# A change to a kernel

A Trainium2 kernel in raw Bass. Each change is traced through the code before it is run; then its result is given, and at the end why.

## The inputs

The reference program's inputs, by name, type and shape:

~~~text
L0_attn_x: float32 [8, 256, 256]
L0_attn_Wq: float32 [256, 2048]
L0_attn_bq: float32 [2048]
L0_attn_Wk: float32 [256, 2048]
L0_attn_bk: float32 [2048]
L0_attn_Wv: float32 [256, 2048]
L0_attn_bv: float32 [2048]
L0_attn_Wo: float32 [2048, 256]
L0_attn_bo: float32 [256]
L0_ffn_router: float32 [256, 8]
L0_ffn_w_up_gate: float32 [8, 256, 352]
L0_ffn_w_down: float32 [8, 176, 256]
L0_ffn_shared_w_up_gate: float32 [256, 1408]
L0_ffn_shared_w_down: float32 [704, 256]
~~~

## The kernel

This version passes the check below. Parts that the changes do not touch are left out, as marked.

~~~python
from contextlib import ExitStack
import concourse.bass as bass
from concourse import mybir
P = 128
F32 = mybir.dt.float32
F32R = mybir.dt.float32r
BF16 = mybir.dt.bfloat16
U32 = mybir.dt.uint32
ALU = mybir.AluOpType
ACT = mybir.ActivationFunctionType
AX_X = mybir.AxisListType.X
LN_EPS = 1e-5
MASKED = -3.0e38
CHUNK = 512
CT = CHUNK // P
CAP_FACTOR = 1.25
TOP_K = 2
D_HEAD = 128
class Split:
    def __init__(self, ctx, nc, name, shape):
        self.hi = ctx.enter_context(nc.sbuf_tensor(name + "_hi", shape, F32R))
        self.lo = ctx.enter_context(nc.sbuf_tensor(name + "_lo", shape, F32R))
def matmul3(nc, out, stationary, moving, first, last, **kw):
    (s_hi, s_lo), (m_hi, m_lo) = stationary, moving
    nc.tensor.matmul(out, s_hi, m_hi, start=first, stop=False, **kw)
    nc.tensor.matmul(out, s_hi, m_lo, start=False, stop=False, **kw)
    return nc.tensor.matmul(out, s_lo, m_hi, start=False, stop=last, **kw)
def pair(split, *at):
    return split.hi[at], split.lo[at]
def sub_rounded(eng, out_lo, full, hi):
    return eng.tensor_tensor(out_lo, full, hi.bitcast(F32), ALU.subtract)
# ... lines 32 to 34 left out
def hold(eng, sem, value):
    eng.wait_ge(sem, value)
    eng.nop(nofuse=True)
class Consts:
    def __init__(self, ctx, nc, n_experts):
        sb = lambda name, shape, dt: ctx.enter_context(nc.sbuf_tensor(name, shape, dt))
        self.ident = sb("ident", [P, P], F32)
        self.ident_bf = sb("ident_bf", [P, P], BF16)
        self.before = sb("before", [P, P], BF16)
# ... lines 44 to 49 left out
    def build(self, pool, sem):
        E = self.expert_id.shape[1]
# ... lines 52 to 83 left out
class LayerNorm:
    def __init__(self, ctx, sems, nc, tag, D):
        sb = lambda name, shape: ctx.enter_context(nc.sbuf_tensor(tag + name, shape, F32))
# ... lines 87 to 91 left out
        sem = lambda name: sems.new(tag + name)
# ... lines 93 to 99 left out
    def vector(self, dve, X, c, u):
# ... lines 101 to 108 left out
        dve.tensor_scalar(self.var_eps[:], self.mean_var[:, :, 1], LN_EPS, None,
                          ALU.add).then_inc(self.s_step, 1)
# ... lines 111 to 120 left out
    def transpose(self, nc, pe, consts, ps, c, u):
        pe.wait_ge(self.s_xn, c + 1)
        for k in range(self.KD):
            for a in range(CT):
                at = (4 + 2 * u + k) * CHUNK + a * P
                ins = nc.tensor.transpose(ps[:, at:at + P], self.xn[u][:, a, k * P:(k + 1) * P], consts.ident[:])
            ins.then_inc(self.s_tp, 1)
    def split_hi(self, nc, act, XT, ps, c, u):
        for k in range(self.KD):
            act.wait_ge(self.s_tp, 1 + 2 * c + k + 1)
            b = (4 + 2 * u + k) * CHUNK
            nc.scalar.activation(XT.hi[:, k, bass.ds(c * CHUNK, CHUNK)], ps[:, b:b + CHUNK], ACT.Copy).then_inc(self.s_hi, 1)
    def split_lo(self, nc, dve, XT, ps, c, u):
        for k in range(self.KD):
            dve.wait_ge(self.s_hi, 2 * c + k + 1)
            b = (4 + 2 * u + k) * CHUNK
            cols = bass.ds(c * CHUNK, CHUNK)
            sub_rounded(nc.vector, XT.lo[:, k, cols], ps[:, b:b + CHUNK], XT.hi[:, k, cols]).then_inc(self.s_lo, 1)
def ffn_block(sems, nc, tag, ps, C, X, w, x_in, out, xbuf, ybuf, fill_xbuf):
    D, E = w["router"].shape
    I = w["w_down"].shape[1]
    J = w["shared_w_down"].shape[0]
# ... lines 143 to 145 left out
    KD = D // P
# ... lines 147 to 153 left out
    HALF = CAP // 2
    NOSLOT = 4 * E * CAP
    UPS = 2 * NJ - 1
    with ExitStack() as ctx:
        sb = lambda name, shape, dt=F32: ctx.enter_context(nc.sbuf_tensor(tag + name, shape, dt))
        sem = lambda name: sems.new(tag + name)
        ln = LayerNorm(ctx, sems, nc, tag, D)
# ... lines 161 to 223 left out
        s_exp, s_cw = sem("gap_exp"), sem("combine_w")
# ... lines 225 to 228 left out
        bank = lambda b, n=CHUNK, p=P: ps[0:p, b * CHUNK:b * CHUNK + n]
# ... lines 230 to 245 left out
        def act_silu(act, n):
            for q in range(NJ):
# ... lines 248 to 250 left out
                nc.scalar.activation(SG[0:m, q % 2, :], bank(2 * (q % 2), p=m), ACT.Silu).then_inc(s_sg, 1)
# ... lines 252 to 271 left out
        def pe_down(pe, n):
            pe.wait_ge(s_hlo, 1 + NJ * (n + 1))
            pe.wait_ge(s_hhi, 1 + NJ * (n + 1))
            for a in range(CT):
                pe.wait_ge(s_y, 1 + CT * n + max(a - 1, 0))
                o = bank(4 + a % 2, D)
                for q in range(NJ):
                    m = jrows(q)
                    cols = slice(q * CHUNK + a * P, q * CHUNK + (a + 1) * P)
# ... lines 281 to 283 left out
        def dve_y(dve, n, c):
            for a in range(CT):
                dve.wait_ge(s_dn, 1 + CT * n + a + 1)
                x = X[:, bass.ds(c * CT + a, 1), :]
                nc.vector.scalar_tensor_tensor(out=x, in0=bank(4 + a % 2, D),
                                               scalar=0.5, in1=x, op0=ALU.mult, op1=ALU.add).then_inc(s_y, 1)
        block = ctx.enter_context(nc.Block())
        @block.sync
        def _(sp):
# ... lines 293 to 299 left out
            for k in range(KD):
                for z in range(2):
                    src = w["shared_w_up_gate"][k * P:(k + 1) * P, z * J:(z + 1) * J]
                    sp.dma_start(raw_up[:, k, 0:2 * P * JF].rearrange("p (j z n) -> p j z n", z=2, n=P)[:, :, z, :],
                                 src[:, 0:P * JF].rearrange("p (j n) -> p j n", n=P)).then_inc(s_wu_raw, 16)
                    sp.dma_start(raw_up[:, k, 2 * P * JF + z * JR:2 * P * JF + (z + 1) * JR],
                                 src[:, P * JF:J]).then_inc(s_wu_raw, 16)
# ... lines 307 to 309 left out
            if fill_xbuf:
# ... lines 311 to 313 left out
                for z in range(2):
                    sp.dma_start(xbuf[z * half * P:(z + 1) * half * P, :].rearrange("(p r) d -> p r d", p=P),
                                 C.zeros[:, None, :].broadcast_to([P, half, D])).then_inc(s_fill, 16)
            def load_up(e):
                src = w["w_up_gate"][bass.ds(e, 1), :, :].rearrange("a (k p) n -> p (a k) n", p=P)
                for dst, at, n in ((0, 0, P), (P, I, P), (2 * P, P, IR), (2 * P + 64, I + P, IR)):
                    sp.dma_start(raw_wu[:, :, dst:dst + n], src[:, :, at:at + n]).then_inc(s_ewu, 16)
            def load_down(e):
                src = w["w_down"][bass.ds(e, 1), :, :].rearrange("a i d -> (a i) d")
                sp.dma_start(raw_wd[:, 0, :], src[0:P, :]).then_inc(s_ewd, 16)
                sp.dma_start(raw_wd[0:IR, 1, :], src[P:I, :]).then_inc(s_ewd, 16)
            def load_rows(e):
                sp.dma_start(XE[:], xbuf[bass.ds(e * CAP, CAP), :].rearrange("(s p) d -> p s d", p=P)).then_inc(s_xe, 16)
            def store_rows(e):
                sp.wait_ge(s_eo, 1 + ST * (e + 1))
                sp.dma_start(ybuf[bass.ds(e * CAP, CAP), :].rearrange("(s p) d -> p s d", p=P), OE[:]).then_inc(s_ybuf, 16)
# ... lines 330 to 359 left out
        def _(pool):
# ... lines 361 to 385 left out
            def expert(e):
                for z in range(4):
# ... lines 388 to 391 left out
                    cols = slice((z // 2) * HALF, (z // 2 + 1) * HALF)
                    nc.gpsimd.tensor_copy(EH[0][z % 2][0:m, cols], HF[0:m, z % 2, 0:HALF]).then_inc(s_ehhi, 1)
# ... lines 394 to 398 left out
            def gather(j, r):
# ... lines 400 to 403 left out
                nc.gpsimd.tensor_copy(GS[:, s, :], GIX[:, bass.ds(c, 1), r % CT::CT]).then_inc(s_gix, 1)
# ... lines 405 to 419 left out
        def _(act):
# ... lines 421 to 429 left out
            with act.Fori(0, NCH // 2) as i:
                for u in range(2):
                    ln.split_hi(nc, act, XT, ps, 2 * i + u, u)
                for u in range(2):
                    act.wait_ge(s_ltp, 2 * i + u + 1)
                    nc.scalar.activation(LT[:, u, :], bank(4 + u, p=64), ACT.Copy).then_inc(s_lt, 1)
                act_silu(act, i)
            act.wait_ge(s_slot, 1 + 5 * NCH)
            nc.scalar.activation(GAP[:], GAP[:], ACT.Exp).then_inc(s_exp, 1)
# ... lines 439 to 446 left out
            def rows(e):
                for g, (s0, ns) in enumerate(TG):
                    act.wait_ge(s_etp, 3 * e + g + 1)
                    src = bank(4 + g, ns * D).rearrange("p (s k t) -> p k s t", k=KD, t=P)
                    dst = XET.hi[:, :, s0 * P:(s0 + ns) * P].rearrange("p k (s t) -> p k s t", t=P)
                    split_hi(dst, src).then_inc(s_ext_hi, 1)
            def silus(e):
                for z in range(4):
# ... lines 455 to 457 left out
                    nc.scalar.activation(SG[0:m, z % 2, 0:HALF], bank((0, 2, 3, 1)[z], HALF, m), ACT.Silu).then_inc(s_esg, 1)
            def outs(e):
                act.wait_ge(s_oe_free, 1 + e)
                for s in range(ST):
                    act.wait_ge(s_edn, 1 + ST * e + s + 1)
                    nc.scalar.activation(OE[:, s, :], bank(7 - 4 * (s % 2), D), ACT.Copy).then_inc(s_eo, 1)
# ... lines 464 to 477 left out
        def _(dve):
# ... lines 479 to 486 left out
            sub_rounded(nc.vector, RT[:, :, 32:32 + E], raw_r[:], RT[:, :, 0:E]).then_inc(s_rt, 1)
            dve.wait_ge(s_su_hi, KD)
            for k in range(KD):
                sub_rounded(nc.vector, SU.lo[:, k, :], raw_up[:, k, :], SU.hi[:, k, :]).then_inc(s_su_lo, 1)
            dve.wait_ge(s_sd_hi, 2)
            sub_rounded(nc.vector, SD.lo[:, 0:JF, :], raw_dn[:, 0:JF, :], SD.hi[:, 0:JF, :]).then_inc(s_sd_lo, 1)
            sub_rounded(nc.vector, SD.lo[0:JR, JF, :], raw_dn[0:JR, JF, :], SD.hi[0:JR, JF, :]).then_inc(s_sd_lo, 1)
            if x_in is not None:
                dve.wait_ge(s_x, 16 * NCH)
            def rank(c, u):
# ... lines 497 to 516 left out
                nc.vector.tensor_tensor(M[u][:], OH[u][:, 0:CT, :], OH[u][:, CT:2 * CT, :], ALU.add).then_inc(s_chosen, 1)
                dve.wait_ge(s_chosen, c + 1)
                nc.vector.tensor_reduce(MS[:], M[u][:].rearrange("p a e -> p e a"), AX_X, ALU.add).then_inc(s_rank, 1)
            def slots(c, u):
# ... lines 521 to 526 left out
                nc.vector.tensor_reduce(PK[:], POS[:], AX_X, ALU.add).then_inc(s_slot, 1)
# ... lines 528 to 530 left out
                nc.vector.scalar_tensor_tensor(out=SLOT[:], in0=PK[:], scalar=float(CAP - 1), in1=BASE[u][:],
                                               op0=ALU.min, op1=ALU.add).then_inc(s_slot, 1)
                dve.wait_ge(s_slot, 1 + 5 * c + 3)
                nc.vector.tensor_copy(GIX[:, bass.ds(c, 1), :], SLOT[:]).then_inc(s_slot, 1)
                nc.vector.tensor_tensor(SCI[u][:], SLOT[:], OVER[:], ALU.add).then_inc(s_slot, 1)
            with dve.Fori(0, NCH // 2) as i:
# ... lines 537 to 542 left out
                for u in range(2):
                    rank(2 * i + u, u)
                    if u == 0:
                        dve.wait_ge(s_rank, 6 * (2 * i) + 6)
                        dve.wait_ge(s_pos, 1 + 2 * i)
                        nc.vector.tensor_tensor(CARRY[1][:], CARRY[0][:], MS[:], ALU.add).then_inc(s_carry, 1)
# ... lines 549 to 555 left out
                nc.vector.tensor_tensor(CARRY[0][:], CARRY[1][:], MS[:], ALU.add).then_inc(s_carry, 1)
# ... lines 557 to 559 left out
            dve.wait_ge(s_exp, 1)
            nc.vector.tensor_scalar(inv, gap, 1.0, None, ALU.add).then_inc(s_cw, 1)
            dve.wait_ge(s_cw, 1)
            nc.vector.reciprocal(inv, inv).then_inc(s_cw, 1)
# ... lines 564 to 571 left out
            def weights_up(e):
                dve.wait_ge(s_ewu_hi, e + 1)
                sub_rounded(nc.vector, WU.lo[:], raw_wu[:], WU.hi[:]).then_inc(s_ewu_lo, 1)
            def weights_down(e):
                dve.wait_ge(s_ewd_hi, e + 1)
                sub_rounded(nc.vector, WD.lo[:], raw_wd[:], WD.hi[:]).then_inc(s_ewd_lo, 1)
            def rows(e):
                for g, (s0, ns) in enumerate(TG):
                    dve.wait_ge(s_ext_hi, 3 * e + g + 1)
                    for k in range(KD):
                        src = bank(4 + g, ns * D).rearrange("p (s k t) -> p k s t", k=KD, t=P)[:, k]
                        cols = slice(s0 * P, (s0 + ns) * P)
                        hi = XET.hi[:, k, cols].rearrange("p (s t) -> p s t", t=P)
                        ins = sub_rounded(nc.vector, XET.lo[:, k, cols].rearrange("p (s t) -> p s t", t=P), src, hi)
                    ins.then_inc(s_ext_lo, 1)
            def prod(e, z):
# ... lines 588 to 593 left out
                nc.vector.tensor_tensor(HF[0:m, z % 2, 0:HALF], SG[0:m, z % 2, 0:HALF],
                                        ps[p0:p0 + m, b * CHUNK:b * CHUNK + HALF], ALU.mult).then_inc(s_eprod, 1)
            def h_lo(e, z):
                m = P if z % 2 == 0 else IR
                cols = slice((z // 2) * HALF, (z // 2 + 1) * HALF)
                dve.wait_ge(s_ehhi, 1 + 4 * e + z + 1)
                sub_rounded(nc.vector, EH[1][z % 2][0:m, cols], HF[0:m, z % 2, 0:HALF],
                            EH[0][z % 2][0:m, cols]).then_inc(s_ehlo, 1)
# ... lines 602 to 616 left out
            def combine(j, r):
                t, s = (NT // 2) * j + r, r % 4
                c = (NCH // 2) * j + r // CT
                x = X[:, bass.ds(t, 1), :]
                dve.wait_ge(s_gat[s], 32 * (2 * j + r // 4 + 1))
                dve.wait_ge(s_y, 1 + CT * (NCH // 2 + j))
                for k in range(TOP_K):
                    dve.wait_ge(s_comb, 1 + 2 * t + k)
                    nc.vector.scalar_tensor_tensor(out=x, in0=G[:, s, k, :], scalar=CW[:, bass.ds(c, 1), k * CT + r % CT],
                                                   in1=x, op0=ALU.mult, op1=ALU.add).then_inc(s_comb, 1)
# ... lines 627 to 639 left out
        def _(pe):
# ... lines 641 to 644 left out
            with pe.Fori(0, NCH // 2) as i:
                pe.wait_ge(s_y, 1 + CT * i)
                ln.transpose(nc, pe, C, ps, 2 * i, 0)
                pe.wait_ge(s_slot, 1 + 5 * 2 * i)
                ln.transpose(nc, pe, C, ps, 2 * i + 1, 1)
                for u in range(2):
                    c = 2 * i + u
                    pe.wait_ge(ln.s_lo, 2 * c + 2)
                    for k in range(KD):
                        for z, m in enumerate((XT.hi, XT.lo)):
                            ins = nc.tensor.matmul(bank(4 + u, p=64), RT[:, k, :], m[:, k, bass.ds(c * CHUNK, CHUNK)],
                                                   start=(k == 0 and z == 0), stop=(k == KD - 1 and z == 1))
                    ins.then_inc(s_ltp, 1)
                for u in range(2):
                    pe.wait_ge(s_lt, 2 * i + u + 1)
                    for a in range(CT):
                        at = 6 * CHUNK + (u * CT + a) * E
                        ins = nc.tensor.matmul(ps[:, at:at + E], LT[:, u, a * P:(a + 1) * P], C.fold[:], start=True, stop=True)
# ... lines 663 to 665 left out
                for u in range(2):
# ... lines 667 to 669 left out
                    for a in range(CT):
                        at = 7 * CHUNK + (u * CT + a) * E
                        o = ps[:, at:at + E]
                        nc.tensor.matmul(o, C.before[:], M[u][:, a, :], start=True, stop=False)
                        for b in range(a):
                            nc.tensor.matmul(o, C.ones[:], M[u][:, b, :], start=False, stop=False)
                        ins = nc.tensor.matmul(o, C.ones[:], CARRY[u][:], start=False, stop=True)
# ... lines 677 to 679 left out
            def transposes(e):
                pe.wait_ge(s_xe, 16 * (e + 1))
                pe.wait_ge(s_ext_lo, 1 + 3 * e)
                for g, (s0, ns) in enumerate(TG):
                    for s in range(ns):
                        for k in range(KD):
                            at = (4 + g) * CHUNK + s * D + k * P
                            ins = nc.tensor.transpose(ps[:, at:at + P], XE[:, s0 + s, k * P:(k + 1) * P], C.ident[:])
                    ins.then_inc(s_etp, 1)
            def up(e):
                pe.wait_ge(s_ewu_lo, e + 1)
                pe.wait_ge(s_ext_lo, 1 + 3 * e + 3)
                for z, (col, m, b) in enumerate([(0, P, 0), (P, P, 1), (2 * P, 64 + IR, 2),
# ... lines 693 to 697 left out
                    for k in range(KD):
                        ins = matmul3(nc, bank(b, HALF, m), pair(WU, slice(None), k, slice(col, col + m)),
                                      pair(XET, slice(None), k, slice(h * HALF, (h + 1) * HALF)), k == 0, k == KD - 1)
                    ins.then_inc(s_eup, 1)
            def down(e):
                pe.wait_ge(s_ewd_lo, e + 1)
                pe.wait_ge(s_ehlo, 1 + 4 * e + 4)
                for s in range(ST):
                    pe.wait_ge(s_eo, 1 + ST * e + max(s - 1, 0))
                    o = bank(7 - 4 * (s % 2), D)
                    for i, m in enumerate((P, IR)):
                        ins = matmul3(nc, o, (EH[0][i][0:m, s * P:(s + 1) * P], EH[1][i][0:m, s * P:(s + 1) * P]),
                                      pair(WD, slice(0, m), i), i == 0, i == 1)
# ... lines 711 to 725 left out
def attention_block(sems, nc, tag, ps, C, X, io):
    T, D = X.shape[1] * P, X.shape[2]
    HD = io["L0_attn_Wq"].shape[1]
    NB, S = io["L0_attn_x"].shape[0:2]
    NH = HD // D_HEAD
    KD = D // P
    HG = 4
    NG = NH // HG
    NPAIR = NB // 2
    NIT = NG * NPAIR
    GW = HG * D_HEAD
    NCH = T // CHUNK
    SCALE = 1.0 / float(D_HEAD) ** 0.5
    assert 2 * S == CHUNK == GW and S == 2 * P and KD == 2 and NCH == NPAIR and D == 2 * P
    with ExitStack() as ctx:
        sb = lambda name, shape, dt=F32: ctx.enter_context(nc.sbuf_tensor(tag + name, shape, dt))
        sem = lambda name: sems.new(tag + name)
        ln = LayerNorm(ctx, sems, nc, tag, D)
        XT = Split(ctx, nc, tag + "xT", [P, KD, T])
        XV = Split(ctx, nc, tag + "xT_pair", [P, KD, CHUNK])
        RK = sb("raw_k", [P, HG, KD, D_HEAD])
# ... lines 747 to 749 left out
        WQ = Split(ctx, nc, tag + "wq", [P, KD, HD])
        WK = Split(ctx, nc, tag + "wk", [P, HG, KD, D_HEAD])
        WV = Split(ctx, nc, tag + "wv", [P, KD, GW])
        WO = Split(ctx, nc, tag + "wo", [P, HG, D])
        BIAS = sb("bias", [P, 3, NH])
        BROW = sb("bias_rows", [3 * NH, P])
        BO = sb("bo", [P, D])
        Q = Split(ctx, nc, tag + "q", [P, 2, HG * S])
# ... lines 758 to 770 stand in the diff
        s_wq_hi, s_wq_lo = sem("wq_hi"), sem("wq_lo")
        s_rv, s_ro = sem("raw_v_in"), sem("raw_o_in")
        s_wk, s_wv, s_wo = sem("wk"), sem("wv"), sem("wo")
        s_bo = sem("bo_added")
        s_xv = sem("xv_in")
        s_sc = sem("scores")
        s_mx, s_nm = sem("max"), sem("neg_max")
        s_exp = sem("exp")
        s_rs = sem("rsum")
# ... lines 780 to 802 stand in the diff
        @block.sync
        def _(sp):
            def load_k(g, j):
                sp.dma_start(RK[:, j, :, :], io["L0_attn_Wk"][:, bass.ds(g * GW + j * D_HEAD, D_HEAD)]
                             .rearrange("(k p) n -> p k n", p=P)).then_inc(s_rk[j], 16)
            def load_v(g):
                sp.dma_start(RV[:], io["L0_attn_Wv"][:, bass.ds(g * GW, GW)]
                             .rearrange("(k p) n -> p k n", p=P)).then_inc(s_rv, 16)
            def load_o(g):
                sp.dma_start(RO[:], io["L0_attn_Wo"][bass.ds(g * GW, GW), :]
                             .rearrange("(h p) n -> p h n", p=P)).then_inc(s_ro, 16)
            def load_pair(p):
                cols = bass.ds(p * CHUNK, CHUNK)
                for to, at in ((XV.hi, XT.hi), (XV.lo, XT.lo)):
                    sp.dma_start(to[:].bitcast(F32), at[:, :, cols].bitcast(F32)).then_inc(s_xv, 16)
            def load_q(r):
                sp.dma_start(RQ[:, r % 2, :, :], io["L0_attn_Wq"][:, r * QC * P:(r + 1) * QC * P]
# ... lines 820 to 826 left out
            for z, name in enumerate(("L0_attn_bq", "L0_attn_bk", "L0_attn_bv")):
                sp.dma_start(BROW[z * NH:(z + 1) * NH, :], io[name].rearrange("(h p) -> h p", p=P)).then_inc(s_bias, 16)
            sp.dma_start(BO[:], io["L0_attn_bo"][None, :].broadcast_to([P, D])).then_inc(s_bias, 16)
            for r in range(2, NQ):
                sp.wait_ge(s_wq_lo, r - 1)
                load_q(r)
            sp.wait_ge(ln.s_lo, 2)
            sp.wait_ge(ln.s_hi, 2)
# ... lines 835 to 841 stand in the diff
                sp.wait_ge(s_wk, 2 * HG * (g + 1))
                for j in range(HG):
                    load_k(g + 1, j)
                sp.wait_ge(s_wv, 2 * (g + 1))
                load_v(g + 1)
                pairs(g, NPAIR)
                sp.wait_ge(s_wo, 2 * HG * (g + 1))
                load_o(g + 1)
            pairs(NG - 1, NPAIR - 1)
            sp.wait_ge(s_xv, 32 * NIT)
        @block.gpsimd
        def _(pool):
            def split(dst_hi, dst_lo, raw, sem, count):
                nc.gpsimd.tensor_copy(dst_hi, raw).then_inc(sem, 1)
                pool.wait_ge(sem, count + 1)
                sub_rounded(nc.gpsimd, dst_lo, raw, dst_hi).then_inc(sem, 1)
            def split_k(g, j):
                hold(pool, s_rk[j], 16 * (g + 1))
                split(WK.hi[:, j], WK.lo[:, j], RK[:, j], s_wk, 2 * (HG * g + j))
            def split_v(g):
                hold(pool, s_rv, 16 * (g + 1))
                split(WV.hi[:], WV.lo[:], RV[:], s_wv, 2 * g)
# ... lines 864 to 874 stand in the diff
                    ln.pool(nc.gpsimd, C, 2 * i + u)
                if i == 0:
                    for j in range(HG):
                        split_k(0, j)
                    split_v(0)
                for u in range(2):
                    c = 2 * i + u
                    pool.wait_ge(s_bias, 64)
                    pool.wait_ge(ln.s_xn, c + 1)
                    x = X[:, c * CT:(c + 1) * CT, :]
                    nc.gpsimd.tensor_tensor(x, x, BO[:, None, :].broadcast_to([P, CT, D]), ALU.add).then_inc(s_bo, 1)
            split_o(0, 0)
# ... lines 887 to 902 stand in the diff
                            split_v(g + 1)
                        if j == HG - 1:
                            pool.wait_ge(s_eh, HG + n - 2)
                            split_o(g + 1, 0)
            with pool.Fori(0, NG - 1) as g:
# ... lines 908 to 910 left out
        def _(act):
            for i in range(NCH // 2):
                for r in range(i * NQ // 2, (i + 1) * NQ // 2):
                    act.wait_ge(s_wq_in[r % 2], 16 * (r // 2 + 1))
                    cols = slice(r * QC * P, (r + 1) * QC * P)
                    nc.scalar.activation(WQ.hi[:, :, cols], RQ[:, r % 2, :, :], ACT.Copy).then_inc(s_wq_hi, 1)
                for u in range(2):
                    ln.split_hi(nc, act, XT, ps, 2 * i + u, u)
            act.wait_ge(s_bcol, 1)
            def weightsT(n):
# ... lines 921 to 973 stand in the diff
                for u in range(2):
                    if i:
                        dve.wait_ge(ln.s_tp, 1 + 4 * i)
                    ln.vector(nc.vector, X, 2 * i + u, u)
                for u in range(2):
                    ln.split_lo(nc, dve, XT, ps, 2 * i + u, u)
                for r in range(i * NQ // 2, (i + 1) * NQ // 2):
                    cols = slice(r * QC * P, (r + 1) * QC * P)
                    dve.wait_ge(s_wq_hi, r + 1)
# ... lines 983 to 989 stand in the diff
                    dve.wait_ge(s_pt_hi, 2 * n + b + 1)
                    sub_rounded(nc.vector, PT.lo[:, b, :], bank(TB[b], 3 * P), PT.hi[:, b, :]).then_inc(s_pt_lo, 1)
            def maxes(n):
                dve.wait_ge(s_sc, n + 1)
                nc.vector.tensor_reduce(MX[:], ps[:, 0:2 * CHUNK].rearrange("p (b n) -> p b n", b=2)[:, :, 0:3 * P]
                                        .rearrange("p b (t s) -> p b t s", s=P), AX_X, ALU.max).then_inc(s_mx, 1)
                dve.wait_ge(s_mx, 2 * n + 1)
# ... lines 997 to 1084 stand in the diff
                    for t in range(2):
                        at = SB[b] * CHUNK + t * P
                        o, width = ps[:, at:at + (t + 1) * P], (t + 1) * P
                        matmul3(nc, o, q(t), k(t), True, False)
                        ins = nc.tensor.matmul(o[:, width - P:width], C.ident_bf[:], C.causal[:], start=False, stop=True)
                ins.then_inc(s_sc, 1)
            def keys(m, b, j, p):
# ... lines 1092 to 1111 stand in the diff
                            ins = matmul3(nc, o, pair(WQ, slice(None), k, slice(col, col + P)), moving,
# ... lines 1113 to 1156 stand in the diff
                        else:
# ... lines 1158 to 1191 stand in the diff
    w = {k: io["L0_ffn_" + k] for k in ("router", "w_up_gate", "w_down", "shared_w_up_gate", "shared_w_down")}
    E = w["router"].shape[1]
    CAP = -(-int(T * TOP_K * CAP_FACTOR) // E)
    o = out.rearrange("b t d -> (b t) d")
    xbuf = nc.dram_tensor("expert_in", (E * CAP, D), F32, kind="Internal").ap()
    ybuf = nc.dram_tensor("expert_out", (E * CAP, D), F32, kind="Internal").ap()
    with ExitStack() as ctx:
        ps = ctx.enter_context(nc.psum_tensor("ps", [P, 8 * CHUNK], F32))
        X = ctx.enter_context(nc.sbuf_tensor("x", [P, T // P, D], F32))
        C = Consts(ctx, nc, E)
        first_sems = Sems(nc)
        ffn_block(first_sems, nc, "f1_", ps, C, X, w, x, None, xbuf, ybuf, True)
        first_sems.clear()
        attention_block(Sems(nc), nc, "at_", ps, C, X, io)
        ffn_block(Sems(nc), nc, "f2_", ps, C, X, w, None, o, xbuf, ybuf, False)
# ... lines 1207 to 1209 left out
def kernel(**inputs):
# ... lines 1211 to 1216 left out
    for name in _INS:
        a = _np.ascontiguousarray(inputs[name])
        arrays["in_" + name] = a
        io[name] = nc.dram_tensor("in_" + name, a.shape, _mybir.dt.from_np(a.dtype), kind="ExternalInput").ap()
# ... lines 1221 to 1224 left out
~~~

## The check

Each version is built for the chip and then run in the instruction-level simulator with its race detector on. The run must end, and the outputs must be finite and agree with the reference within bounds. A version can fail by a data race, a semaphore race, a deadlock, NaN or inf, wrong values, a read of memory that it has not written, or a refusal by the build. The simulator fills memory that was never written with NaN and refuses most reads of bytes that still belong to an earlier tile.

## Change 1, to the kernel above

~~~diff
--- before.py
+++ after.py
@@ -758,13 +758,13 @@
         QF = sb("q_full", [P, 2, CHUNK])
         K = Split(ctx, nc, tag + "k", [P, CHUNK])
         V = Split(ctx, nc, tag + "v", [P, CT, GW])
-        PR = sb("weights", [P, 2, 3 * P])
+        PR = sb("weights", [P, 2, 2, 3 * P])
         PT = Split(ctx, nc, tag + "weightsT", [P, 2, 3 * P])
-        O = Split(ctx, nc, tag + "headT", [P, 2, CHUNK])
+        O = Split(ctx, nc, tag + "headT", [P, CHUNK])
         MX = sb("max", [P, 2, 3])
         NM = sb("neg_max", [P, 2, 2])
         SUM = sb("sum", [P, 2, 2])
-        RS = sb("rsum", [P, 2, 2])
+        RS = sb("rsum", [P, 2, 2, 2])
         s_bias, s_bt, s_bcol = sem("bias_in"), sem("biasT_psum"), sem("bias_cols")
         s_rk = [sem(f"raw_k_in{j}") for j in range(HG)]
         s_wq_in = [sem(f"wq_in{u}") for u in range(2)]
@@ -780,23 +780,27 @@
         s_norm = sem("norm")
         s_pt = sem("weightsT_psum")
         s_pt_hi, s_pt_lo = sem("weightsT_hi"), sem("weightsT_lo")
-        s_o, s_o_hi, s_o_lo = sem("head_psum"), sem("head_hi"), sem("head_lo")
         s_pr, s_pr_hi, s_pr_lo = sem("proj_psum"), sem("proj_hi"), sem("proj_lo")
         s_qf = sem("q_full")
         s_eh = sem("out_steps")
         s_ya = sem("y_added")
         bank = lambda b, n=CHUNK: ps[:, b * CHUNK:b * CHUNK + n]
-        SB, OB, YB, PB = (0, 1), 3, 4, 6
-        TB = (2, 0)
+        SB, TB, YB, PB = (0, 1), (2, 3), 4, 6
         QB = HD // D_HEAD
         QT = S // QB
         NQ = QB * 2 * HG * QT // CHUNK
         QC = QB // NQ
-        NPR = HG + CT + NQ
-        M0 = 1 + NQ
-        assert NPR % 2 == 0
-        def tile_of(it, j):
-            return M0 + NPR * it + (CT + j if j else 0)
+        NPR = 2 * HG + CT + NQ
+        assert NPR % 2 == 0 and HG == CT == NQ == 4
+        def key_tile(it, j, first=False):
+            return NQ + NPR * it + (0, 2 + CT, 4 + CT, 6 + CT)[j] + (first and j == 0)
+        def query_tile(it):
+            return 1 if isinstance(it, int) and it == 0 else NPR * it - 1
+        def head_tile(it, j, last=False):
+            return NQ + NPR * it + (1, 3 + CT, 5 + CT, 7 + CT + NQ)[j] - ((1 + NQ) * (last and j == HG - 1))
+        def value_tile(it):
+            return NQ + NPR * it + 2
+        bank_of = lambda m: PB + m % 2
         q_full = lambda r: QF[:, r % 2, :].rearrange("p (c b i) -> p c b i", c=QC, b=2)
         q_cols = lambda q, r: q[:].rearrange("p b (i c) -> p c b i", c=QB)[:, r * QC:(r + 1) * QC]
         block = ctx.enter_context(nc.Block())
@@ -835,7 +839,7 @@
             load_pair(0)
             def pairs(g, n):
                 with sp.Fori(0, n) as p:
-                    sp.wait_ge(s_pr, M0 + NPR * (NPAIR * g + p) + 1 + CT)
+                    sp.wait_ge(s_pr, value_tile(NPAIR * g + p) + CT)
                     sp.wait_ge(ln.s_lo, 2 * NCH)
                     load_pair((p + 1) % NPAIR)
             with sp.Fori(0, NG - 1) as g:
@@ -864,11 +868,11 @@
             def split_o(g, j):
                 hold(pool, s_ro, 16 * (g + 1))
                 split(WO.hi[:, j], WO.lo[:, j], RO[:, j], s_wo, 2 * (HG * g + j))
-            def norms(n):
+            def norms(n, u):
                 for b in range(2):
                     hold(pool, s_rs, 2 * n + b + 1)
                     for t, cols in enumerate((slice(0, P), slice(P, 3 * P))):
-                        nc.gpsimd.tensor_scalar(PR[:, b, cols], PR[:, b, cols], RS[:, b, t:t + 1], None,
+                        nc.gpsimd.tensor_scalar(PR[:, u, b, cols], PR[:, u, b, cols], RS[:, u, b, t:t + 1], None,
                                                 ALU.mult).then_inc(s_norm, 1)
             for i in range(NCH // 2):
                 for u in range(2):
@@ -887,16 +891,16 @@
             def group(g, last):
                 n0 = HG * NPAIR * g
                 for j in range(HG):
-                    norms(n0 + j)
+                    norms(n0 + j, j % 2)
                     if j:
                         pool.wait_ge(s_eh, HG + n0 + j - HG + 1)
                         split_o(g, j)
                 with pool.Fori(1, NPAIR - 1) as p:
                     for j in range(HG):
-                        norms(n0 + HG * p + j)
+                        norms(n0 + HG * p + j, j % 2)
                 for j in range(HG):
                     n = n0 + HG * (NPAIR - 1) + j
-                    norms(n)
+                    norms(n, j % 2)
                     if not last:
                         split_k(g + 1, j)
                         if j == 1:
@@ -921,53 +925,55 @@
                 for b in range(2):
                     act.wait_ge(s_pt, 2 * n + b + 1)
                     nc.scalar.activation(PT.hi[:, b, :], bank(TB[b], 3 * P), ACT.Copy).then_inc(s_pt_hi, 1)
-            def exps(n):
+            def exps(n, u):
+                if not (isinstance(n, int) and n < 2):
+                    act.wait_ge(s_pt, 2 * n - 2)
                 hold(act, s_nm, n + 1)
                 for b in range(2):
                     for t, cols in enumerate((slice(0, P), slice(P, 3 * P))):
                         src = bank(SB[b], 3 * P)[:, cols]
-                        nc.scalar.activation(PR[:, b, cols], src, ACT.Exp, bias=NM[:, b, t:t + 1], scale=SCALE,
+                        nc.scalar.activation(PR[:, u, b, cols], src, ACT.Exp, bias=NM[:, b, t:t + 1], scale=SCALE,
                                              accum_out=SUM[:, b, t:t + 1]).then_inc(s_exp, 1)
             def keys(m, b, h):
                 hold(act, s_pr, m + 1)
-                nc.scalar.activation(K.hi[:], bank(PB + b), ACT.Identity,
-                                     bias=BIAS[:, 1, bass.ds(h, 1)]).then_inc(s_pr_hi, 1)
+                nc.scalar.activation(K.hi[:], bank(b), ACT.Identity, bias=BIAS[:, 1, bass.ds(h, 1)]).then_inc(s_pr_hi, 1)
             def queries(it):
                 for r in range(NQ):
                     act.wait_ge(s_qf, NQ * it + r + 1)
                     nc.scalar.activation(q_cols(Q.hi, r), q_full(r), ACT.Copy).then_inc(s_pr_hi, 1)
-            def heads(n, h, u):
-                if not (isinstance(n, int) and n < 2):
-                    act.wait_ge(s_eh, HG + n - 1)
-                hold(act, s_o, n + 1)
-                nc.scalar.activation(O.hi[:, u, :], bank(OB), ACT.Identity, bias=BIAS[:, 2, bass.ds(h, 1)]).then_inc(s_o_hi, 1)
-            def values(m, b):
+            def head(m, b, h):
+                hold(act, s_pr, m + 1)
+                nc.scalar.activation(O.hi[:], bank(b), ACT.Identity, bias=BIAS[:, 2, bass.ds(h, 1)]).then_inc(s_pr_hi, 1)
+            def values(it):
                 for a in range(CT):
-                    act.wait_ge(s_pr, m + a + 1)
-                    nc.scalar.activation(V.hi[:, a, :], bank(PB + (b + a) % 2), ACT.Copy).then_inc(s_pr_hi, 1)
+                    act.wait_ge(s_pr, value_tile(it) + a + 1)
+                    nc.scalar.activation(V.hi[:, a, :], bank(bank_of(value_tile(0) + a)), ACT.Copy).then_inc(s_pr_hi, 1)
             def steps(it, first, last):
+                g = it // NPAIR
                 for j in range(HG):
-                    n, m, b = HG * it + j, tile_of(it, j), tile_of(0, j) % 2
-                    g = it // NPAIR
+                    n = HG * it + j
                     if not (first and j == 0):
                         weightsT(n - 1)
-                    exps(n)
+                    exps(n, j % 2)
                     if not (last and j == HG - 1):
-                        keys(m, b, g * HG + j + 1 if j < HG - 1 else ((it + 1) // NPAIR) * HG)
-                    if not last and j == HG - 1:
-                        queries(it + 1)
+                        keys(key_tile(it, j, first), bank_of(key_tile(0, j, first)),
+                             g * HG + j + 1 if j < HG - 1 else ((it + 1) // NPAIR) * HG)
+                        if j == HG - 1:
+                            queries(it + 1)
                     if not (first and j == 0):
-                        heads(n - 1, g * HG + j - 1 if j else ((it - 1) // NPAIR) * HG + HG - 1, (j - 1) % 2)
+                        head(head_tile(it, j, last), bank_of(head_tile(0, j, last)),
+                             g * HG + j - 1 if j else ((it - 1) // NPAIR) * HG + HG - 1)
                     if j == 0:
-                        values(m + 1, b + 1)
-            keys(0, 0, 0)
+                        values(it)
+            keys(0, bank_of(0), 0)
             queries(0)
             steps(0, True, False)
             with act.Fori(1, NIT - 1) as it:
                 steps(it, False, False)
             steps(NIT - 1, False, True)
             weightsT(HG * NIT - 1)
-            heads(HG * NIT - 1, NH - 1, (HG - 1) % 2)
+            m = head_tile(NIT - 1, HG - 1, True) + 1
+            head(m, bank_of(m), NH - 1)
         @block.vector
         def _(dve):
             for i in range(NCH // 2):
@@ -983,7 +989,7 @@
                     sub_rounded(nc.vector, WQ.lo[:, :, cols], RQ[:, r % 2, :, :],
                                 WQ.hi[:, :, cols]).then_inc(s_wq_lo, 1)
             dve.wait_ge(s_bt, 1)
-            nc.vector.tensor_copy(BIAS[:].rearrange("p z h -> p (z h)"), bank(OB, 3 * NH)).then_inc(s_bcol, 1)
+            nc.vector.tensor_copy(BIAS[:].rearrange("p z h -> p (z h)"), bank(TB[0], 3 * NH)).then_inc(s_bcol, 1)
             dve.wait_ge(s_bcol, 1)
             def weightsT(n):
                 for b in range(2):
@@ -997,88 +1003,88 @@
                 nc.vector.tensor_tensor(MX[:, :, 1], MX[:, :, 1], MX[:, :, 2], ALU.max).then_inc(s_mx, 1)
                 dve.wait_ge(s_mx, 2 * n + 2)
                 nc.vector.tensor_scalar(NM[:], MX[:, :, 0:2], -SCALE, None, ALU.mult).then_inc(s_nm, 1)
-            def sums(n):
+            def sums(n, u):
                 for b in range(2):
                     dve.wait_ge(s_exp, 4 * n + 2 * b + 2)
-                    nc.vector.reciprocal(RS[:, b, :], SUM[:, b, :]).then_inc(s_rs, 1)
-            def biased_lo(lo, src, bias, hi, sem):
-                nc.vector.scalar_tensor_tensor(out=lo, in0=src, scalar=bias, in1=hi.bitcast(F32),
-                                               op0=ALU.add, op1=ALU.subtract).then_inc(sem, 1)
-            def keys(m, b, h):
+                    nc.vector.reciprocal(RS[:, u, b, :], SUM[:, b, :]).then_inc(s_rs, 1)
+            def biased_lo(m, lo, b, bias, hi):
                 dve.wait_ge(s_pr_hi, m + 1)
-                biased_lo(K.lo[:], bank(PB + b), BIAS[:, 1, bass.ds(h, 1)], K.hi[:], s_pr_lo)
-            def query_bias(m, b, r):
+                nc.vector.scalar_tensor_tensor(out=lo, in0=bank(b), scalar=bias, in1=hi.bitcast(F32),
+                                               op0=ALU.add, op1=ALU.subtract).then_inc(s_pr_lo, 1)
+            def query_bias(it, r):
+                m = query_tile(it) + r
                 dve.wait_ge(s_pr, m + 1)
-                if not (isinstance(m, int) and m == 1):
+                if not (isinstance(it, int) and it == 0 and r == 0):
                     dve.wait_ge(s_pr_lo, m - 1)
                 nc.vector.tensor_tensor(QF[:, r % 2, :].rearrange("p (c t) -> p c t", c=QC),
-                                        bank(PB + b).rearrange("p (c t) -> p c t", c=QC),
+                                        bank(bank_of(query_tile(0) + r)).rearrange("p (c t) -> p c t", c=QC),
                                         BIAS[:, 0, r * QC:(r + 1) * QC, None].broadcast_to([P, QC, CHUNK // QC]),
                                         ALU.add).then_inc(s_qf, 1)
-            def query_lo(m, r):
-                dve.wait_ge(s_pr_hi, m + 1)
-                sub_rounded(nc.vector, q_cols(Q.lo, r), q_full(r), q_cols(Q.hi, r)).then_inc(s_pr_lo, 1)
             def queries(it):
-                m, b = 1 + NPR * it, 1
-                query_bias(m, b, 0)
+                query_bias(it, 0)
                 for r in range(NQ):
                     if r < NQ - 1:
-                        query_bias(m + r + 1, (b + r + 1) % 2, r + 1)
-                    query_lo(m + r, r)
-            def heads(n, h, u):
-                dve.wait_ge(s_o_hi, n + 1)
-                biased_lo(O.lo[:, u, :], bank(OB), BIAS[:, 2, bass.ds(h, 1)], O.hi[:, u, :], s_o_lo)
-            def values(m, b):
+                        query_bias(it, r + 1)
+                    dve.wait_ge(s_pr_hi, query_tile(it) + r + 1)
+                    sub_rounded(nc.vector, q_cols(Q.lo, r), q_full(r), q_cols(Q.hi, r)).then_inc(s_pr_lo, 1)
+            def head(m, b, h):
+                biased_lo(m, O.lo[:], b, BIAS[:, 2, bass.ds(h, 1)], O.hi[:])
+            def values(it):
                 for a in range(CT):
-                    dve.wait_ge(s_pr_hi, m + a + 1)
-                    sub_rounded(nc.vector, V.lo[:, a, :], bank(PB + (b + a) % 2), V.hi[:, a, :]).then_inc(s_pr_lo, 1)
+                    dve.wait_ge(s_pr_hi, value_tile(it) + a + 1)
+                    sub_rounded(nc.vector, V.lo[:, a, :], bank(bank_of(value_tile(0) + a)), V.hi[:, a, :]).then_inc(s_pr_lo, 1)
             def add_y(it):
                 if isinstance(it, int) and it == 0:
                     dve.wait_ge(s_bo, NCH)
                 dve.wait_ge(s_eh, HG + HG * (it + 1))
                 x = X[:, bass.ds((it % NPAIR) * CT, CT), :].rearrange("p c d -> p (c d)")
                 nc.vector.tensor_tensor(x, x, ps[:, YB * CHUNK:(YB + 2) * CHUNK], ALU.add).then_inc(s_ya, 1)
+            def keys(m, b, h):
+                biased_lo(m, K.lo[:], b, BIAS[:, 1, bass.ds(h, 1)], K.hi[:])
             def steps(it, first, last):
+                g = it // NPAIR
                 for j in range(HG):
-                    n, m, b = HG * it + j, tile_of(it, j), tile_of(0, j) % 2
-                    g = it // NPAIR
+                    n = HG * it + j
+                    maxes(n)
                     if not (first and j == 0):
                         weightsT(n - 1)
-                    maxes(n)
-                    sums(n)
+                    sums(n, j % 2)
                     if not (last and j == HG - 1):
-                        keys(m, b, g * HG + j + 1 if j < HG - 1 else ((it + 1) // NPAIR) * HG)
-                    if not last and j == HG - 1:
-                        queries(it + 1)
-                    if not (first and j == 0):
-                        heads(n - 1, g * HG + j - 1 if j else ((it - 1) // NPAIR) * HG + HG - 1, (j - 1) % 2)
-                    if j == 0:
-                        values(m + 1, b + 1)
+                        keys(key_tile(it, j, first), bank_of(key_tile(0, j, first)),
+                             g * HG + j + 1 if j < HG - 1 else ((it + 1) // NPAIR) * HG)
+                        if j == HG - 1:
+                            queries(it + 1)
                     if j == 1 and not first:
                         add_y(it - 1)
-            keys(0, 0, 0)
+                    if not (first and j == 0):
+                        head(head_tile(it, j, last), bank_of(head_tile(0, j, last)),
+                             g * HG + j - 1 if j else ((it - 1) // NPAIR) * HG + HG - 1)
+                    if j == 0:
+                        values(it)
+            keys(0, bank_of(0), 0)
             queries(0)
             steps(0, True, False)
             with dve.Fori(1, NIT - 1) as it:
                 steps(it, False, False)
             steps(NIT - 1, False, True)
             weightsT(HG * NIT - 1)
-            heads(HG * NIT - 1, NH - 1, (HG - 1) % 2)
+            m = head_tile(NIT - 1, HG - 1, True) + 1
+            head(m, bank_of(m), NH - 1)
             add_y(NIT - 1)
         @block.tensor
         def _(pe):
             open_at_one(pe, ln.s_tp, *[s_eh] * HG)
             pe.wait_ge(s_bias, 64)
-            nc.tensor.transpose(bank(OB, 3 * NH), BROW[:], C.ident[0:3 * NH, 0:3 * NH]).then_inc(s_bt, 1)
+            nc.tensor.transpose(bank(TB[0], 3 * NH), BROW[:], C.ident[0:3 * NH, 0:3 * NH]).then_inc(s_bt, 1)
             for i in range(NCH // 2):
                 for u in range(2):
                     if i:
                         pe.wait_ge(ln.s_lo, 2 * (2 * i + u) - 2)
                     ln.transpose(nc, pe, C, ps, 2 * i + u, u)
-            def scores(n, j, m):
-                pe.wait_ge(s_pr_lo, m + 1)
+            def scores(n, j, count):
+                pe.wait_ge(s_pr_lo, count)
                 if not (isinstance(n, int) and n == 0):
-                    pe.wait_ge(s_pt_lo, 2 * n)
+                    pe.wait_ge(s_exp, 4 * n)
                 for b in range(2):
                     q = lambda t: pair(Q, slice(None), b, slice(j * S + t * P, j * S + (t + 1) * P))
                     k = lambda t: pair(K, slice(None), slice(b * S, b * S + (t + 1) * P))
@@ -1092,20 +1098,20 @@
                 if not (isinstance(m, int) and m == 0):
                     pe.wait_ge(s_pr_lo, m - 1)
                 for k in range(KD):
-                    ins = matmul3(nc, bank(PB + b), pair(WK, slice(None), j, k),
+                    ins = matmul3(nc, bank(b), pair(WK, slice(None), j, k),
                                   pair(XT, slice(None), k, bass.ds(p * CHUNK, CHUNK)), k == 0, k == KD - 1)
                 ins.then_inc(s_pr, 1)
             def queries(it):
-                m = 1 + NPR * it
+                m = query_tile(it)
                 p, g = it % NPAIR, it // NPAIR
                 xt = [a[:].rearrange("p k (q b g i) -> p k q b g i", q=NPAIR, b=2, g=NG) for a in (XT.hi, XT.lo)]
                 for r in range(NQ):
                     if r >= 2:
                         pe.wait_ge(s_qf, NQ * it + r - 1)
-                    elif not (isinstance(it, int) and r == 0):
+                    elif not (isinstance(it, int) and it == 0 and r == 0):
                         pe.wait_ge(s_pr_lo, m + r - 1)
                     for c in range(QC):
-                        o = bank(PB + (1 + r) % 2)[:, c * P:(c + 1) * P]
+                        o = bank(bank_of(query_tile(0) + r))[:, c * P:(c + 1) * P]
                         col = (r * QC + c) * P
                         for k in range(KD):
                             moving = tuple(a[:, k, bass.ds(p, 1), :, bass.ds(g, 1), :] for a in xt)
@@ -1113,44 +1119,49 @@
                                           k == 0, k == KD - 1)
                     ins.then_inc(s_pr, 1)
             pe.wait_ge(s_bcol, 1)
-            def heads(n, j):
+            def head(n, j, m, b):
                 pe.wait_ge(s_pt_lo, 2 * n + 2)
-                if not (isinstance(n, int) and n == 0):
-                    pe.wait_ge(s_o_lo, n)
-                for b in range(2):
-                    v = lambda s: pair(V, slice(None), 2 * b + s, slice(j * D_HEAD, (j + 1) * D_HEAD))
-                    o = bank(OB)[:, b * S:(b + 1) * S]
-                    matmul3(nc, o, v(0), pair(PT, slice(None), b, slice(0, S)), True, False)
-                    ins = matmul3(nc, o[:, P:S], v(1), pair(PT, slice(None), b, slice(S, 3 * P)), False, True)
-                ins.then_inc(s_o, 1)
-            def values(it, m, b):
+                pe.wait_ge(s_pr_lo, m - 1)
+                for z in range(2):
+                    v = lambda t: pair(V, slice(None), 2 * z + t, slice(j * D_HEAD, (j + 1) * D_HEAD))
+                    o = bank(b)[:, z * S:(z + 1) * S]
+                    matmul3(nc, o, v(0), pair(PT, slice(None), z, slice(0, S)), True, False)
+                    ins = matmul3(nc, o[:, P:S], v(1), pair(PT, slice(None), z, slice(S, 3 * P)), False, True)
+                ins.then_inc(s_pr, 1)
+            def values(it):
                 pe.wait_ge(s_xv, 32 * (it + 1))
                 for a in range(CT):
-                    pe.wait_ge(s_pr_lo, m + a - 1)
+                    m = value_tile(it) + a
+                    pe.wait_ge(s_pr_lo, m - 1)
                     for k in range(KD):
-                        ins = matmul3(nc, bank(PB + (b + a) % 2), pair(XV, slice(None), k, slice(a * P, (a + 1) * P)),
+                        ins = matmul3(nc, bank(bank_of(value_tile(0) + a)), pair(XV, slice(None), k, slice(a * P, (a + 1) * P)),
                                       pair(WV, slice(None), k), k == 0, k == KD - 1)
                     ins.then_inc(s_pr, 1)
-            def transposes(n):
+            def transposes(n, u):
+                if not (isinstance(n, int) and n == 0):
+                    pe.wait_ge(s_pt_lo, 2 * n)
                 for b in range(2):
                     pe.wait_ge(s_norm, 4 * n + 2 * b + 2)
                     for i in range(3):
                         at = TB[b] * CHUNK + i * P
-                        ins = nc.tensor.transpose(ps[:, at:at + P], PR[:, b, i * P:(i + 1) * P], C.ident[:])
+                        ins = nc.tensor.transpose(ps[:, at:at + P], PR[:, u, b, i * P:(i + 1) * P], C.ident[:])
                     ins.then_inc(s_pt, 1)
-            def outputs(n, j):
-                pe.wait_ge(s_o_lo, n + 1)
+            def outputs(n, j, m):
+                pe.wait_ge(s_pr_lo, m + 1)
                 for a in range(CT):
                     o = ps[:, YB * CHUNK + a * D:YB * CHUNK + (a + 1) * D]
-                    ins = matmul3(nc, o, pair(O, slice(None), j % 2, slice(a * P, (a + 1) * P)), pair(WO, slice(None), j),
+                    ins = matmul3(nc, o, pair(O, slice(None), slice(a * P, (a + 1) * P)), pair(WO, slice(None), j),
                                   j == 0 and a % 2 == 0, j == HG - 1 and a % 2 == 1, skip_group_check=True)
                 ins.then_inc(s_eh, 1)
             def steps(it, first, last):
                 g = it // NPAIR
                 for j in range(HG):
-                    n, m, b = HG * it + j, tile_of(it, j), tile_of(0, j) % 2
-                    scores(n, j, tile_of(it, j - 1) if j else tile_of(it, 0) - 1)
+                    n = HG * it + j
+                    scores(n, j, key_tile(it, j - 1, first) + 1 if j else query_tile(it) + NQ)
+                    if not (first and j == 0):
+                        transposes(n - 1, (j - 1) % 2)
                     if not (last and j == HG - 1):
+                        m, b = key_tile(it, j, first), bank_of(key_tile(0, j, first))
                         if j < HG - 1:
                             pe.wait_ge(s_wk, 2 * (HG * g + j + 2))
                             keys(m, b, j + 1, it % NPAIR)
@@ -1158,34 +1169,35 @@
                             pe.wait_ge(s_wk, 2 * (HG * ((it + 1) // NPAIR) + 1))
                             keys(m, b, 0, (it + 1) % NPAIR)
                             queries(it + 1)
-                    if j == 1:
-                        pe.wait_ge(s_pr_lo, tile_of(it, 0) + 1 + CT)
-                    if not (first and j == 0):
-                        heads(n - 1, (j - 1) % HG)
-                    if j == 0:
-                        pe.wait_ge(s_wv, 2 * (g + 1))
-                        values(it, m + 1, b + 1)
-                    transposes(n)
                     if j >= 2:
                         if j == 2 and not first:
                             pe.wait_ge(s_ya, it)
                         pe.wait_ge(s_wo, 2 * (HG * g + j - 1))
-                        outputs(n - 2, j - 2)
+                        outputs(n - 2, j - 2, head_tile(it, j - 1))
                     elif not first:
                         pe.wait_ge(s_wo, 2 * (HG * ((it - 1) // NPAIR) + j + 3))
-                        outputs(n - 2, j + 2)
+                        outputs(n - 2, j + 2, head_tile(it, 0) if j else head_tile(it - 1, HG - 1))
+                    if j == 1:
+                        pe.wait_ge(s_pr_lo, value_tile(it) + CT)
+                    if not (first and j == 0):
+                        head(n - 1, (j - 1) % HG, head_tile(it, j, last), bank_of(head_tile(0, j, last)))
+                    if j == 0:
+                        pe.wait_ge(s_wv, 2 * (g + 1))
+                        values(it)
             pe.wait_ge(s_wk, 2)
             pe.wait_ge(ln.s_lo, 2 * NCH)
-            keys(0, 0, 0, 0)
+            keys(0, bank_of(0), 0, 0)
             pe.wait_ge(s_wq_lo, NQ)
             queries(0)
             steps(0, True, False)
             with pe.Fori(1, NIT - 1) as it:
                 steps(it, False, False)
             steps(NIT - 1, False, True)
-            outputs(HG * NIT - 2, HG - 2)
-            heads(HG * NIT - 1, HG - 1)
-            outputs(HG * NIT - 1, HG - 1)
+            m = head_tile(NIT - 1, HG - 1, True)
+            transposes(HG * NIT - 1, (HG - 1) % 2)
+            outputs(HG * NIT - 2, HG - 2, m)
+            head(HG * NIT - 1, HG - 1, m + 1, bank_of(m + 1))
+            outputs(HG * NIT - 1, HG - 1, m + 1)
 def macaron(nc, io, out):
     x = io["L0_attn_x"].rearrange("b t d -> (b t) d")
     T, D = x.shape
~~~

### Trace

1. The diff in order, with no judgement.
   - Buffers: `PR` becomes [P,2,2,3P], `RS` [P,2,2,2], `O` [P,CHUNK].
   - Names: `s_o`, `s_o_hi`, `s_o_lo` go. Banks become SB 0,1; TB 2,3; YB 4,5; PB 6,7. `NPR` = 16. `tile_of` becomes `key_tile`, `query_tile`, `head_tile`, `value_tile`.
   - SP: `pairs` waits on `value_tile(...) + CT`.
   - Pool: `norms(n, u)`.
   - ACT: `exps(n, u)` gains an `s_pt` wait; `head` uses `s_pr` and `s_pr_hi`.
   - DVE: `maxes(n)` moves ahead of `weightsT(n - 1)`; `add_y` stands before `head`; the bias copy reads bank 2.
   - PE: `scores` waits on `s_exp`; `transposes(n - 1)` moves to the next step, ahead of keys; `outputs` precedes `head`.

2. Do the tile numbers match the order of increments? Initially PE issues key 0 and queries 1..4.
   - Pair 0: key 5 (4+0+True), values 6..9, key 10, head 11, key 12, head 13, key 14, queries 15..18 (`NPR * it - 1` at it=1), head 19.
   - Pair 1: key 20, head 21, values 22..25, 26, 27, 28, 29, key 30, queries 31..34, head 35.
   - Last pair at base B=4+16it: keys and heads reach B+9, then head B+15-5 = B+10 and the final head B+11.

   ACT and DVE issue key, queries, head, values in PE's order. The numbering is gapless on all three engines.

3. Do the banks agree in the loop, where parity comes from it=0? `NPR` is even. Key 20 and `key_tile(0,0,False)`=4 both give bank 6; the first pair passes `first` and gets 5, bank 7. Query 15 and 1 are odd, value 22 and 6 even, head 21 and 5 odd. The last head uses `head_tile(0,3,True)`=14, even like B+10; the final one uses its own number. All agree.

4. Is a PB bank overwritten early? Keys, heads and values wait `s_pr_lo >= m - 1`, so tile m-2 is finished. Queries r=0,1 wait `m + r - 1`. For r>=2, `s_qf >= NQ*it + r - 1` covers the copy of tile r-2 out of PSUM. Head 19 waits 18, so tile 17 is done. The QF slot is guarded by `s_pr_lo >= m - 1` in `query_bias`; at it=0, r=1 that asks for 1, which key 0 supplies. No early write.

5. SB banks: `scores(n)` has lost its `s_pt_lo` wait. It has `pe.wait_ge(s_exp, 4 * n)`, four increments per head, so all exponentials through n-1 are complete. Those followed `s_nm`, hence the maxima. Bank 0 no longer holds transposes. NM is also safe, because `maxes(n)` follows `s_sc`, after `s_exp`.

6. TB banks and PT: `transposes(n)` waits `s_pt_lo >= 2n`, so both readers of head n-1 are done, ACT's read being implied by `s_pt_hi`. PT is single. ACT overwrites it for n-1 after `s_pt` from `transposes(n-1)`, which PE issues after `head(n-2)`; the Trainium skill's TensorE page says matmuls complete in program order. The old PT readers have therefore finished. The bias transpose in bank 2 is read before `s_bcol`, on which PE waits ahead of the steps.

7. PR, SUM and RS: can `exps(n)` overwrite slot n%2 while it is in use? At n=2 it waits `s_pt >= 2`, which is head 0 transposed. In general 2n-2 covers heads 0..n-2, and `weightsT(n-1)` ahead of it already demanded 2n. SUM is single: `s_pt` of n-1 descends from `s_norm`, then `s_rs` of n-1, so the reciprocals have read it. `sums(n, u)` follows DVE's `weightsT(n-1)`, which descends from norms(n-1), so RS slot n-2 is free. Pool, ACT, DVE and PE use u = n%2; PE passes `(j - 1) % 2` for n-1, and HG is even.

8. Single `O`: does head n-1 overwrite it before `outputs(n-2)` reads? PE runs outputs first, then head, whose `s_pr` increment is what ACT waits on. Output waits are `s_pr_lo >= m + 1` with m = `head_tile(it, j-1)` for j>=2, `head_tile(it,0)` for j=1, and `head_tile(it-1,3)` for j=0: at it=1 these are 27 and 29, 21 and 19, exactly the heads issued one step earlier. In the tail, `outputs` uses m and head uses m+1; then outputs waits for m+1. DVE's read of O.hi is finished too, since `s_pr_lo` is its increment.

9. K, Q and V: `scores` waits `key_tile(it,j-1)+1`, or `query_tile(it)+NQ`: 5 at pair 0, 19 at pair 1, covering the key and all queries. K and Q are overwritten only after tiles PE issued behind the scores that read them. V is overwritten after value tiles issued behind `head(n-1)` at j=0; step j=1 waits `value_tile + CT`. SP reloads XV after `s_pr` 10 for pair 0, tiles 6..9 finished.

10. Is there a cycle? In step n PE needs exps(n-1) and K for `scores`, both supplied in step n-1. DVE `maxes(n)` then frees ACT's `exps(n)`. ACT first wants `s_pt` 2n from `transposes(n-1)`, which needs norms(n-1) and thus sums(n-1), all earlier. DVE `weightsT(n-1)` needs only ACT's preceding block. At j=1 `add_y(it-1)` wants `s_eh` 4+4·it; its last `outputs` stands before `head` on PE and needs head_tile(it,0), done in step 0. PE's j=2 `s_ya >= it` follows. Nothing circles.

11. Pool's weight splits: WO[j] is rewritten at `s_eh >= n0+j+1`, that is outputs through n0+j-4, issued at PE step n0+j-2. The tail's `HG + n - 2` covers outputs n-3, issued in step n-1. `split_v(g+1)` comes after norms of j=1, whose scores follow the values matmuls. `split_k(g+1,j)` comes after norms whose scores follow the last use of that key weight. All reachable and ordered.

12. Legality: PR is in SBUF for Pool, and PSUM is read by ACT and DVE only. Per partition PR adds 3072 bytes, RS 16, and the two O halves give back 4096, so space shrinks. `first and j == 0` adds a Python False to a loop expression; nothing printed makes that a refusal. YB flags and the s_ya guard are unchanged.

13. Weighing: no fault was found. The riskiest new access is the single `O.hi` write in `head` beside `outputs(n-2)`. It is closed by PE issuing `outputs` ahead of `head`, with ACT holding on `s_pr, m + 1`. The expectation is a pass, the residual doubt lying in the symbolic arithmetic.

Verdict before the run: it passes the check (chance of passing: 90 in 100).

### Result

The version passed the check.

## Why change 1 passed

A near version failed with a data race:

~~~text
PsumBankConflict: PSUM bank conflict (core 0): PE WRITE(ps) and the earlier Activation READ(ps) both use PSUM bank 7, partitions 0-31, and nothing orders them: the earlier instruction is Activation instruction #195 and engine PE is only synchronized with Activation instructions through #194.
Prior Instruction I-3407 : ACT Activation out=[dt.float32r@at_headT_hi_set:[[512, 128], [1, 512]]] in=[dt.float32@ps_set+3584:[[4096, 128], [1, 512]], dt.float32@at_bias_set+33:[[48, 128], [1, 1]], 1, 0] func=ActivationFunctionType.Identity  update:S[at_proj_hi]++1
[cut]
~~~

From that version to this one:

~~~diff
--- before.py
+++ after.py
@@ -1109,5 +1109,5 @@
                     if r >= 2:
                         pe.wait_ge(s_qf, NQ * it + r - 1)
-                    elif not (isinstance(it, int) and r == 0):
+                    elif not (isinstance(it, int) and it == 0 and r == 0):
                         pe.wait_ge(s_pr_lo, m + r - 1)
                     for c in range(QC):
~~~

The easiest break is query tile 15, which PE issues while step `j = 3` of pair 0 calls `queries(it + 1)` with the Python integer 1. It goes into bank 7, where tile 13, the head for n=1, was placed one step before. The guard `elif not (isinstance(it, int) and it == 0 and r == 0)` exempts only the first query tile, so tile 15 runs `pe.wait_ge(s_pr_lo, m + r - 1)`, a wait for 14. That covers tiles 0 to 13, DVE's last read and ACT's before it.

Without `it == 0`, the integer 1 also skips the wait. PE then has only 13 from `scores` (`key_tile(0, 2) + 1`) and 13 from key 14, which cover tiles 0 to 12. The message fits: the ACT read at `ps_set+3584` is bank 7, and the bias at offset 33 is row 2, head 1, given NH = 16 (48 / 3). The printed part does not name the PE instruction, but the one line that differs changes the wait of query 15 alone.

The short guard also stood in the passing kernel. There tile 13 was the query and tile 11, a key, was the last in bank 7; `scores` waited for `s_pr_lo` 12. Moving heads into the same banks removed that cover. The rule that two engines on one bank and quadrant must be ordered is in the message and in the Trainium skill's PSUM page.

The trace in hindsight. The forecast was right. Step 4 decided it, stating the wait of m + r - 1, but it never examined the guard or ran query 15, where the wait is for 14 and tile 13 is at stake. Its words "Queries r=0,1 wait `m + r - 1`" are false for one tile: at it=0, r=0 no such wait is issued. Tile 1 is protected by `pe.wait_ge(ln.s_lo, 2 * NCH)` before `keys(0, bank_of(0), 0, 0)`. Step 13 named the `O.hi` write as riskiest, while the near run broke at the PSUM bank. The other counts hold on recount. The pass settles step 12's doubt over `first and j == 0` in a loop expression, and step 13's over symbolic arithmetic. Chip behaviour is not run.

To carry over. When more kinds of tile are moved into a shared pair of PSUM banks, recheck each wait that Python skips on an integer argument: evaluate it for every integer call, including the `it + 1` call from an unrolled first trip, and name the bank's previous tile.
